# A change to a kernel

A Trainium2 kernel in Tile. Each change is traced through the code before it is run; then its result is given, and at the end why.

## The inputs

From the reference program:

~~~python
kernel_name = 'mk_conv_attn_hybrid_d2_conv_nchw256_8f0463'
~~~

The reference program's inputs, by name, type and shape:

~~~text
x: float32 [8, 256, 32, 32]
L0_conv_q_w: float32 [256, 256]
L0_conv_kv_w: float32 [512, 256]
L0_conv_proj_w: float32 [256, 256]
L0_conv_proj_b: float32 [256]
L0_conv_norm_w: float32 [256]
L0_conv_norm_b: float32 [256]
L0_conv_global_tokens: float32 [256]
L0_conv_ln1_w: float32 [1]
L0_conv_ln1_b: float32 [1]
L0_conv_gqk_w: float32 [512, 256]
L0_conv_gqk_b: float32 [512]
L0_conv_dconv_w: float32 [4, 256, 1, 3, 3]
L0_conv_dconv_b: float32 [4, 256]
L1_attn_Wq: float32 [256, 256]
L1_attn_bq: float32 [256]
L1_attn_Wk: float32 [256, 256]
L1_attn_bk: float32 [256]
L1_attn_Wv: float32 [256, 256]
L1_attn_bv: float32 [256]
L1_ffn_Wr: float32 [256, 8]
L1_ffn_br: float32 [8]
L1_ffn_W1: float32 [8, 256, 256]
L1_ffn_b1: float32 [8, 256]
L1_ffn_g1: float32 [8, 256]
L1_ffn_be1: float32 [8, 256]
L1_ffn_m1: float32 [8, 256]
L1_ffn_v1: float32 [8, 256]
L1_ffn_W2: float32 [8, 256, 256]
L1_ffn_b2: float32 [8, 256]
L1_ffn_g2: float32 [8, 256]
L1_ffn_be2: float32 [8, 256]
L1_ffn_m2: float32 [8, 256]
L1_ffn_v2: float32 [8, 256]
L1_ffn_Wo: float32 [8, 256, 256]
L1_ffn_bo: float32 [8, 256]
~~~

## The kernel

This version passes the check below. Parts that the changes do not touch are left out, as marked.

~~~python
from contextlib import ExitStack
from functools import partial
import concourse.bass as bass
import concourse.tile as tile
from concourse import mybir
from concourse._compat import with_exitstack
F32 = mybir.dt.float32
I32 = mybir.dt.int32
AF = mybir.ActivationFunctionType
ALU = mybir.AluOpType
AX = mybir.AxisListType
PSUM = bass.MemoryType.PSUM
DRAM = bass.MemoryType.DRAM
P = 128
C = 256
HW = 1024
HEADS = 8
DH = 32
SIDES = (32, 16, 11, 5)
OFFS = (0, 1024, 1280, 1401)
NK = 1426
NKC = 12
NT = NK - (NKC - 1) * P
# ... lines 24 to 28 left out
PACE1 = 2.0
CAP = (1.5, 1.5)
NEVER = 1e9
MARGIN = 1.5
AHEAD = {"DVE": 4.0, "ACT": 2.0, "POOL": 1.0, "SP": 10.0}
NEAR = {"DVE": 1.5, "ACT": 2.0, "POOL": 1.0, "SP": 10.0}
BUFS = {"sm": 2, "sx": 1}
AHEAD3 = 3
PACE2 = 8.0
NBOUND = 64
NSTAGED = 64
LIMIT = 1e12
KEY_CHUNKS = [(i * P, min(P, NK - i * P)) for i in range(NKC)]
KEY_SLICES = [(0, 512), (512, 512), (1024, 402)]
K_ID, K_GRP, K_ONE, K_S11, K_S5, K_HEAD, K_I32, K_SEL, K_END = 0, 128, 256, 384, 505, 530, 658, 690, 706
V_NW, V_NB, V_PB, V_GLO, V_GB, V_LW, V_LB, V_DW, V_DB, V_END = 0, 2, 4, 6, 8, 12, 13, 14, 86, 94
class Kit:
# ... lines 46 to 53 stand in the diff
        nc.vector.tensor_scalar(out, var, eps, None, ALU.add)
        nc.gpsimd.tensor_tensor(out, out, self.mhalf[: out.shape[0], 0:1].to_broadcast(out.shape), ALU.pow)
    def layernorm(self, src, dst, n, eps, work, psum, affine=None):
        nc = self.nc
        for s0 in range(0, n, 512):
            w = min(512, n - s0)
            a, d = src[:, :, s0 : s0 + w], dst[:, :, s0 : s0 + w]
            mean = self.tile(psum, [P, 512], "sm")
# ... lines 62 to 69 left out
            tiles = [(t, min(P, w - t)) for t in range(0, w, P)]
            full = sum(tw == P for _, tw in tiles)
            var = self.tile(psum, [P, 512], "sm")
            for i, (t, tw) in enumerate(tiles):
# ... lines 74 to 79 left out
            if full < len(tiles):
                tw = tiles[-1][1]
# ... lines 82 to 89 left out
            if full < len(tiles):
# ... lines 91 to 96 left out
            rb = self.tile(psum, [P, 512], "sm")
# ... lines 98 to 100 left out
            if full < len(tiles):
# ... lines 102 to 105 left out
            if affine is not None:
# ... lines 107 to 111 left out
def advance(gen, steps):
    for _ in range(steps):
        if next(gen, gen) is gen:
# ... lines 115 to 118 left out
def layer0_general(tc, kit, nb, x, t1, consts, consts8, vecs, q_t, kv_t, proj_t, gqk_t):
    nc = tc.nc
    T = kit.tile
    with ExitStack() as ctx:
        wp = ctx.enter_context(tc.tile_pool(name="w0", bufs=1))
        work = ctx.enter_context(tc.tile_pool(name="work0", bufs=1))
# ... lines 125 to 136 left out
        kit.inv = T(wp, [P, P], "inv")
# ... lines 138 to 143 left out
        pjw = weight(proj_t, "pjw", 256)
# ... lines 145 to 165 left out
        kaug = [T(wp, [P, NK], f"kaug{i}") for i in range(3)]
# ... lines 167 to 172 left out
        def project_and_convolve(b, m, acc):
            xp, c = xps[b], m % 2
            p = T(work, [P, NK], "p")
# ... lines 176 to 213 left out
        def prepare_keys(b):
# ... lines 215 to 238 left out
            xp = xps[b] = T(work, [P, 2, NK], "xp", bufs=2)
# ... lines 240 to 276 left out
            flat = xp[:, :, OFFS[3] : NK]
            nc.vector.tensor_tensor(flat, flat, con[:, None, K_S5 : K_S5 + 25].to_broadcast([P, 2, 25]), ALU.mult)
            yield
            acc = ks[b] = T(work, [P, 2, NK], "acc", bufs=3)
            for m in range(2):
                yield from project_and_convolve(b, m, acc)
            yield from kit.layernorm(acc, acc, NK, 1e-5, work, psum, (vec[:, V_NW:], vec[:, V_NB:]))
        def prepare_values(b):
            acc = vs[b] = T(work, [P, 2, NK], "acc", bufs=3)
            for m in range(2):
                yield from project_and_convolve(b, 2 + m, acc)
            yield from kit.layernorm(acc, acc, NK, 1e-5, work, psum, (vec[:, V_NW:], vec[:, V_NB:]))
# ... lines 289 to 306 left out
        def global_token(b):
            keys = ks[b]
            pg = T(work, [HEADS, NK], "p")
            for s0, w in KEY_SLICES:
                ps = T(psum, [P, 512], "sm")
                for c in range(2):
                    nc.tensor.matmul(
                        ps[:HEADS, :w], lhsT=glo[:, c, :], rhs=keys[:, c, s0 : s0 + w], start=c == 0, stop=c == 1
# ... lines 315 to 329 left out
            pt = T(work, [P, NKC * 8], "gpt")
            last, lw = (NKC - 1) * 8, KEY_CHUNKS[-1][1]
            nc.vector.tensor_copy(pt[:, :last], ps[:, :last])
            nc.vector.tensor_copy(pt[:lw, last:], ps[:lw, last : last + 8])
# ... lines 334 to 336 left out
            for kc, (k0, w) in enumerate(KEY_CHUNKS):
                nc.tensor.matmul(
                    ps[:HEADS, :C],
                    lhsT=pt[:w, kc * 8 : kc * 8 + 8],
# ... lines 341 to 344 left out
            own = T(work, [HEADS, C], "own")
            nc.vector.tensor_tensor(own, ps[:HEADS, :C], hmask, ALU.mult)
# ... lines 347 to 349 left out
            for c in range(2):
                nc.tensor.matmul(
                    ps[:, c : c + 1], lhsT=own[:, c * P : (c + 1) * P], rhs=kit.ones[:HEADS, 0:1], start=True, stop=True
# ... lines 353 to 380 left out
            wk = T(work, [P, 2, DH], "wk")
            nc.vector.tensor_tensor(
                wk,
# ... lines 384 to 390 left out
            nc.tensor.matmul(ps[:, :64], lhsT=head, rhs=wk.rearrange("p c w -> p (c w)"), start=True, stop=True)
            wa = T(work, [P, 2, DH], "wa")
            nc.vector.tensor_tensor(
                wa,
# ... lines 395 to 399 left out
            nc.vector.tensor_reduce(r, wa, AX.X, ALU.max)
            nc.vector.tensor_tensor(wa, wa, r.unsqueeze(2).to_broadcast([P, 2, DH]), ALU.subtract)
            nc.scalar.activation(wa, wa, AF.Exp)
            rs = T(work, [P, 2], "wars")
            nc.vector.tensor_reduce(rs, wa, AX.X, ALU.add)
            nc.vector.reciprocal(rs, rs)
            nc.vector.tensor_tensor(wa, wa, rs.unsqueeze(2).to_broadcast([P, 2, DH]), ALU.mult)
            bd = T(work, [P, 2, P], "bd")
            for c in range(2):
                nc.vector.tensor_tensor(
                    bd[:, c, :].rearrange("p (h w) -> p h w", h=4),
                    head.rearrange("p (h w) -> p h w", h=4),
                    wa[:, c : c + 1, :].to_broadcast([P, 4, DH]),
# ... lines 413 to 425 left out
            for c in range(2):
                nc.tensor.matmul(
                    ps[:, c * C : (c + 1) * C], lhsT=bdt[:, c, :], rhs=pjw[:, c, :], start=True, stop=True
# ... lines 429 to 454 left out
        def row_maxima(n):
            qa, ka = qaug[n], kaug[n % 3]
            mx = T(work, [P, 2, 8, 2], "mx")
            for qt in range(8):
                q = [qa[64 * j : 64 * j + DH, qt * P : (qt + 1) * P] for j in range(2)]
                k = [ka[64 * j : 64 * j + DH, :] for j in range(2)]
                ts = [T(psum, [P, HW], "sc") for _ in range(2)]
# ... lines 462 to 468 left out
                for j in range(2):
                    nc.tensor.matmul(t[:, j, : NK - HW], lhsT=q[j], rhs=k[j][:, HW:], start=True, stop=True)
                nc.vector.tensor_reduce(mx[:, :, qt, 1], t[:, :, : NK - HW], AX.X, ALU.max)
# ... lines 472 to 480 left out
        def attend(n, background, steps):
# ... lines 482 to 484 left out
            for half in range(2):
# ... lines 486 to 488 left out
                def values(kc, w, pt):
                    for j in range(2):
                        nc.tensor.matmul(
                            pv[64 * j : 64 * j + 64, :],
                            lhsT=vext[:w, kc, pair, j : j + 2, :].rearrange("p s d -> p (s d)"),
                            rhs=pt[:w, j, :],
# ... lines 495 to 497 left out
                for kc, (k0, w) in enumerate(KEY_CHUNKS):
# ... lines 499 to 504 left out
                    pt = T(work, [P, 2, 512], "pt", bufs=3)
                    nc.scalar.activation(pt[:w], t[:w], AF.Exp, scale=SCALE0)
                    if late is not None:
                        values(*late)
                    late = kc, w, pt
# ... lines 510 to 513 left out
        def finish(n, av):
            b, pair = divmod(n, 4)
            if pair == 0:
                atts[b] = T(work, [P, 2, HW], "att")
            if pair % 2 == 0:
                atts[b, "q"] = T(work, [P, 8, 4, DH], "attq")
            aq = atts[b, "q"]
            ps = T(psum, [P, 8, 4, DH], "sc")
            for qt in range(8):
                nc.tensor.transpose(
                    ps[:, qt].rearrange("p s d -> p (s d)"), av[:, qt * P : (qt + 1) * P], ident
                )
            r = T(work, [P, 8, 2], "attr")
            nc.vector.reciprocal(r, ps[:, :, 1:3, 0])
            a0 = 2 * (pair % 2)
            nc.vector.tensor_tensor(
                aq[:, :, a0 : a0 + 2, :], ps[:, :, 0::3, :], r.unsqueeze(3).to_broadcast([P, 8, 2, DH]), ALU.mult
            )
            if pair % 2:
                ps = T(psum, [P, HW], "sc")
                for qt in range(8):
                    nc.tensor.transpose(
                        ps[:, qt * P : (qt + 1) * P], aq[:, qt].rearrange("p s d -> p (s d)"), ident
                    )
                nc.scalar.copy(atts[b][:, pair // 2, :], ps)
            if pair < 3:
                return
            att, mt, xt = atts[b], mts.pop(b), xs.pop(b)
            for m in range(2):
                ps = T(psum, [P, HW], "sc")
                for half in range(2):
                    sl = slice(half * 512, half * 512 + 512)
                    for c in range(2):
                        nc.tensor.matmul(
                            ps[:, sl],
                            lhsT=mt[:, c, m * P : (m + 1) * P],
                            rhs=att[:, c, sl],
                            start=c == 0,
                            stop=c == 1,
                        )
                nc.vector.scalar_tensor_tensor(
                    xt[:, m, :], ps, vec[:, V_PB + m : V_PB + m + 1], xt[:, m, :], ALU.add, ALU.add
                )
            nc.gpsimd.dma_start(t1[b], xt)
            if b + 2 < nb:
                xs[b + 2] = load_x(b + 2)
# ... lines 560 to 568 left out
        for n in range(4 * nb):
# ... lines 570 to 578 left out
            if done is not None:
                finish(*done)
# ... lines 581 to 588 left out
        finish(*done)
class Flow:
# ... lines 591 to 607 left out
    def __init__(self, tc, kit):
        nc = tc.nc
        self.tc, self.kit = tc, kit
        self.now = dict.fromkeys(("PE", "DVE", "ACT", "POOL", "SP"), 0.0)
        self.last = {}
        self.ready, self.read, self.writer, self.reader, self.slots, self.open = {}, {}, {}, {}, {}, set()
        self.pe = self.Engine(self, "PE", nc.tensor)
        self.ve = self.Engine(self, "DVE", nc.vector)
        self.act = self.Engine(self, "ACT", nc.scalar)
        self.pool = self.Engine(self, "POOL", nc.gpsimd)
        self.sp = self.Engine(self, "SP", nc.sync)
        self.threads = []
        self.cut = {}
        self.also = {}
        self.tiled = None
        self.columns = False
# ... lines 624 to 632 stand in the diff
            self.open.add(t.name)
        return t
    def end(self, name):
        if name in self.open:
            return NEVER
        return max(self.ready.get(name, 0.0), self.read.get(name, 0.0))
    def free(self, tag):
        return min(map(self.end, self.slots.get(tag, [None]) + self.slots.get(self.also.get(tag), [])))
    def cost(self, engine, op, out, ins):
        n = 1
        for s in (out.shape if op != "bn_stats" else ins[0].shape)[1:]:
            n *= s
        if op == "tensor_reduce":
            n = 1
            for s in ins[0].shape[1:]:
# ... lines 648 to 655 left out
        psum = any(i.space == PSUM for i in ins)
        if engine == "ACT":
            return 0.15 + 0.00084 * n + 0.16 * any(i.free_size() == 1 for i in ins[1:])
# ... lines 659 to 669 left out
    def narrow(self, lhsT, rhs):
        return self.columns and self.tiled is not None and tuple(lhsT.shape) == (P, P) and rhs.free_size() >= P
    @staticmethod
    def tiling(ins):
        rows, columns = ins[0].shape[0], ins[0].shape[-1]
# ... lines 675 to 677 left out
    def note(self, engine, op, ins, args, kwargs):
        aps = [a for a in (*args, *kwargs.values()) if hasattr(a, "tensor") or hasattr(a, "space")]
        out = kwargs.get("out", args[0] if args else aps[0])
        srcs = [a for a in aps if a is not out]
        prev = self.last.get(engine)
        if prev is not None:
# ... lines 684 to 689 left out
        self.last[engine] = ins.ins.name
        start = self.now[engine]
        names = [n for a in srcs for n in self.keys(a)]
        outs = self.keys(out)
        for n in (*names, *outs):
            if self.writer.get(n) != engine:
                start = max(start, self.ready.get(n, 0.0))
        for o in outs:
            if self.reader.get(o, engine) != engine:
                start = max(start, self.read.get(o, 0.0))
# ... lines 700 to 709 left out
        self.now[engine] = end = start + cost
        lag = 0.15
        if "dma" in op:
            both = out.space == DRAM and srcs[0].space == DRAM
            size = 4e-3 * out.shape[0] * out.free_size() if out.space != DRAM else 4e-3 * srcs[0].shape[0] * srcs[0].free_size()
            lag = self.transfer(engine, end, size * (0.0054 if engine == "POOL" or both else 0.003))
        for n in {*outs, self.key(out)}:
            self.ready[n] = max(self.ready.get(n, 0.0), end + lag)
            self.writer[n] = "DMA" if "dma" in op else engine
        self.open.difference_update(names)
        for n in {*names, *map(self.key, srcs)}:
            self.read[n] = max(self.read.get(n, 0.0), end + lag)
# ... lines 722 to 734 left out
    def key(a):
        return a.tensor.name if hasattr(a, "tensor") else a.name
    def split(self, tile, *columns):
        name = self.key(tile)
# ... lines 739 to 741 left out
    def keys(self, a):
        name = self.key(a)
        cut = self.cut.get(name)
        if cut is None:
            return [name]
        return [f"{name}/{i}" for i in range(len(cut) - 1) if cut[i] < a.offset + a.free_size() and a.offset < cut[i + 1]]
    def spawn(self, gen, rank):
        thread = [gen, next(gen, None), rank]
        if thread[1] is not None:
# ... lines 751 to 753 left out
    def runnable(self, need, rank=0):
        engine, tiles, tag = need
        if engine is None:
            return tiles()
        at = max([self.ready.get(n, 0.0) for t in tiles for n in self.keys(t)], default=0.0)
        pe = self.now["PE"]
        if engine == "PE":
            until = max(pe, self.free("sc") - 0.5)
            slot = self.free(tag) if tag is not None else 0.0
            return (
                not self.closed
                and (self.credit[rank >= FILLER] > 0 or pe < until - 0.5)
                and at + MARGIN <= until
                and slot <= until
# ... lines 768 to 770 left out
    def resume(self, thread):
        pe = self.now["PE"]
        thread[1] = next(thread[0], None)
        if thread[1] is None:
            self.threads = [t for t in self.threads if t is not thread]
        self.credit[thread[2] >= FILLER] -= self.now["PE"] - pe
    def step(self, pace=None):
        self.closed = pace is None
        if pace is not None:
            for i in range(2):
                self.credit[i] = min(self.credit[i] + pace[i], CAP[i] * pace[i])
        while True:
            thread = next((t for t in self.threads if self.runnable(t[1], t[2])), None)
            if thread is None:
                return
            self.resume(thread)
    def finish(self, done):
        while not done():
            self.credit, self.closed = [1.0, 1.0], False
            thread = next((t for t in self.threads if t[1][0] is None and self.runnable(t[1])), None)
            self.resume(thread or min((t for t in self.threads if self.possible(t[1])), key=self.start))
    def start(self, thread):
        engine, tiles, tag = thread[1]
        at = max([self.ready.get(n, 0.0) for t in tiles for n in self.keys(t)], default=0.0)
        slot = self.free(tag) if tag is not None else 0.0
        return max(at, slot, self.now[engine]) + 0.3 * thread[2]
    def possible(self, need):
        return need[0] is not None and (need[2] is None or self.free(need[2]) < NEVER)
def attention(tc, kit, f, outer, ended, nb, consts, x, t1, t2, hn, bounds, vecs, q_t, kv_t, proj_t, gqk_t, wqk, wqkv, vecs1, w1_d, w1c, gate_d, wrc, vecs2, bnvec):
    nc = tc.nc
    with ExitStack() as ctx:
        l1, shared = outer
        wp = ctx.enter_context(tc.tile_pool(name="w0", bufs=1))
        work = ctx.enter_context(tc.tile_pool(name="work0", bufs=1))
        psum = ctx.enter_context(tc.tile_pool(name="psum0", bufs=1, space=PSUM))
        def T(pool, shape, tag, bufs=1):
            return f.tile(pool, shape, tag, bufs=bufs)
        def small():
            if f.also and f.free("sx") < min(map(f.end, f.slots.get("sm", [None]))):
# ... lines 810 to 812 left out
        f.slots["sx"] = [None]
# ... lines 814 to 832 left out
        pjw = T(l1, [P, 2, C], "p1", bufs=6)
        nc.scalar.dma_start(pjw, proj_t.rearrange("(k p) f -> p k f", p=P))
# ... lines 835 to 852 left out
        def rstd(out, var, eps, scale=1.0):
            f.ve.tensor_scalar(out, var, scale, eps, ALU.mult, ALU.add)
            f.pool.tensor_tensor(out, out, kit.mhalf[: out.shape[0], 0:1].to_broadcast(out.shape), ALU.pow)
        def mix():
# ... lines 857 to 875 left out
            wk = T(l1, [P, 2, DH], "p1", bufs=6)
            f.ve.tensor_tensor(
                wk,
# ... lines 879 to 882 left out
            yield pe(wk, tag="sm")
            ps = small()
            f.pe.matmul(ps[:, :64], lhsT=head, rhs=wk.rearrange("p c w -> p (c w)"), start=True, stop=True)
            yield ve(ps)
            wa = T(l1, [P, 2, DH], "p1", bufs=6)
            f.ve.tensor_tensor(
                wa,
# ... lines 890 to 893 left out
            r = T(wp, [P, 2], "war")
            f.ve.tensor_reduce(r, wa, AX.X, ALU.max)
            f.ve.tensor_tensor(wa, wa, r.unsqueeze(2).to_broadcast([P, 2, DH]), ALU.subtract)
            yield act(wa)
            f.act.activation(wa, wa, AF.Exp)
            yield ve(wa)
            rs = T(wp, [P, 2], "wars")
            f.ve.tensor_reduce(rs, wa, AX.X, ALU.add)
            f.ve.reciprocal(rs, rs)
            f.ve.tensor_tensor(wa, wa, rs.unsqueeze(2).to_broadcast([P, 2, DH]), ALU.mult)
            bd = T(l1, [P, 2, P], "rec1")
            for c in range(2):
                f.ve.tensor_tensor(
                    bd[:, c, :].rearrange("p (h w) -> p h w", h=4),
                    head.rearrange("p (h w) -> p h w", h=4),
                    wa[:, c : c + 1, :].to_broadcast([P, 4, DH]),
# ... lines 910 to 919 left out
            ps = small()
            for c in range(2):
                f.pe.matmul(
                    ps[:, c * C : (c + 1) * C], lhsT=bdt[:, c, :], rhs=pjw[:, c, :], start=True, stop=True
                )
            yield ve(ps)
            raw = T(l1, [P, 2, C], "s")
            f.ve.tensor_copy(raw, ps.rearrange("p (c q) -> p c q", c=2))
            for c in range(2):
                f.ve.tensor_scalar(mt[:, c, :], raw[:, c, :], vec[:, V_NW + c : V_NW + c + 1], None, ALU.mult)
            yield pe(raw, tag="sm")
            ps = small()
# ... lines 932 to 951 left out
        def pe(*tiles, tag=None):
            return "PE", tiles, tag
        def ve(*tiles):
            return "DVE", tiles, None
        def act(*tiles, tag=None):
            return "ACT", tiles, tag
        def pool(*tiles):
            return "POOL", tiles, None
        def sp(*tiles):
            return "SP", tiles, None
        def until(cond):
            return None, cond, None
# ... lines 964 to 966 left out
        def maps(xp):
            for m in (2, 3, 0, 1):
                c = m % 2
                yield until(
                    lambda: read[0] >= len(todo) - 1 and len(todo) < (3 + 2 * max(freed[0], 2) if freed[0] else 5)
                )
                p = pmaps[len(todo) % 2]
                acc = T(work, [P, NK], "acc", bufs=3)
                for s0, w in KEY_SLICES:
                    if s0 >= HW:
                        yield until(lambda: len(done) >= len(todo) - 1)
# ... lines 978 to 998 left out
                            )
                todo.append((c, p, acc))
        def windows(tap, n):
            dy, dx = tap // 3 - 1, tap % 3 - 1
            return dy, dx, max(0, -dy), n - max(0, dy), max(0, -dx), n - max(0, dx)
        pmaps = [T(work, [P, NK], f"p{i}") for i in range(2)]
        for t in pmaps:
            f.split(t, 512, HW)
        first, large, whole, pooled, asked = {}, [], [], [], []
        def first_diagonals():
            middle = T(l1, [P, 2, P], "rec1")
# ... lines 1010 to 1017 left out
        def first_maps(xp):
            for m in range(4):
                if m < 2:
                    p = T(work, [P, 4, 512], "pt", bufs=6).rearrange("p j q -> p (j q)")
                    acc = T(l1, [P, NK], "v") if m else T(work, [P, NK], "kn", bufs=3)
                else:
                    p = pmaps[m - 2]
                    acc = T(work, [P, NK], "acc", bufs=3)
                for t in (p, acc):
                    if t is not p or m < 2:
                        f.split(t, 512, HW)
                first[m] = p, acc
            for m, s0 in [(m, s0) for g in (0, 2) for s0 in (0, 512) for m in (g, g + 1)] + [(m, HW) for m in range(4)]:
                if s0 == HW:
                    yield until(lambda: pooled)
                w = min(512, NK - s0)
# ... lines 1034 to 1058 left out
                if (m, s0) == (3, 512):
                    large.append("maps")
# ... lines 1061 to 1063 left out
        def first_keys(half):
            n = SIDES[0]
            middle, rest = first["diag"]
            for m in range(2):
# ... lines 1068 to 1072 left out
                for i, tap in enumerate((4, 0, 1, 2, 3, 5, 6, 7, 8)):
                    dy, dx, y0, y1, x0, x1 = windows(tap, n)
                    y0, y1 = max(y0, 16 * half), min(y1, 16 * half + 16)
                    f.pe.matmul(
                        pout[:, y0 - 16 * half : y1 - 16 * half, x0:x1],
                        lhsT=rest[:, 8 * m + i - 1, :] if i else middle[:, m, :],
                        rhs=pin[:, y0 + dy : y1 + dy, x0 + dx : x1 + dx],
                        start=i == 0,
                        stop=i == 8,
                    )
                f.act.activation(acc[:, half * 512 : half * 512 + 512], ps, AF.Identity, bias=db(m, 0))
            large.append(("keys", half))
        def taps(c, s, p, acc, base=0):
            n, o = SIDES[s], OFFS[s]
            pin = p[:, o - base : o - base + n * n].rearrange("p (h w) -> p h w", h=n)
            pout = acc[:, o : o + n * n].rearrange("p (h w) -> p h w", h=n)
            for tap in range(9):
# ... lines 1090 to 1097 left out
        def first_taps():
            for m in (2, 3):
                yield until(lambda: "maps" in large)
                yield from taps(m - 2, 0, *first[m])
                large.append(("values", m))
                read[0] += 1
            yield until(lambda: whole)
# ... lines 1105 to 1110 left out
        def convolve():
            for m in range(4, 4 * nb):
                yield until(lambda: len(todo) > m)
# ... lines 1114 to 1118 left out
        def statistics(st, n, eps, mean=None):
            var = T(l1, [P, n], f"var{n}")
            dev = T(l1, [P, n], f"dev{n}")
            if mean is not None:
# ... lines 1123 to 1130 left out
        def by_tokens(accs, dst, k0):
# ... lines 1132 to 1149 left out
            for u, (_, w) in enumerate(chunks):
# ... lines 1151 to 1157 left out
            for u, (_, w) in enumerate(chunks):
# ... lines 1159 to 1204 left out
        def prepare(b):
            if b:
                yield until(lambda: len(asked) == 4)
# ... lines 1208 to 1237 left out
            xl = T(work, [P, 2, NK - HW], "xl")
# ... lines 1239 to 1274 left out
        def fetch_queries():
            for b in range(1, nb):
                for c in range(2):
                    yield until(lambda: made[0] > b and turn[0] >= 2 * b - 1 + c)
                    q = qs[b, c] = T(work, [P, HW], "q", bufs=2)
                    f.sp.dma_start(q, hn[b][:, c])
        def value_tokens(b, g):
            if b == 0:
                yield until(lambda: {("values", 2), ("values", 3)}.issubset(large) if g < 2 else {2, 3}.issubset(whole))
# ... lines 1284 to 1292 left out
        def key_tokens(b, g):
            if b == 0:
                yield until(lambda: ("keys", g) in large if g < 2 else {0, 1}.issubset(whole))
# ... lines 1296 to 1299 left out
            for c in range(2):
                if g == 0:
                    yield until(lambda: turn[0] >= 2 * b - 2 + c)
                    ks[b, c] = T(work, [P, NK], "kn", bufs=3)
# ... lines 1304 to 1306 left out
                for u, (_, tw) in enumerate(KEY_CHUNKS[4 * g : 4 * g + 4]):
# ... lines 1308 to 1310 left out
        def keys_and_values(b):
            yield until(lambda: b == 0 or len(done) >= 4 * b + 2 and turn[0] >= 2 * b - 2)
# ... lines 1313 to 1315 left out
            if b:
                yield until(lambda: len(vts[b]) == 3)
                freed[0] += 1
                yield until(lambda: len(done) >= 4 * b + 4)
            for g in range(3):
                yield from key_tokens(b, g)
            if b == 0:
                yield until(lambda: len(vts[b]) == 3)
                freed[0] += 1
            freed[0] += 1
        def scores(b, c, sl, kc):
# ... lines 1327 to 1331 left out
            pt = T(work, [P, 4, 512], "pt", bufs=6)
            f.act.activation(pt[:w], t[:w], AF.Exp, scale=SCALE0)
            return pt
        def values(b, c, kc, pt, pv):
            w = KEY_CHUNKS[kc][1]
            for j in range(4):
                h = 4 * c + j
                f.pe.matmul(
                    pv[DH * j : DH * j + DH, :],
                    lhsT=vts[b][kc // 4][:w, kc % 4, h * DH : (h + 1) * DH],
                    rhs=pt[:w, j, :],
# ... lines 1343 to 1345 left out
        def tail_scores(b):
            t = T(psum, [P, 4, 512], "sc")
            for j in range(4):
                r = slice(DH * j, DH * j + DH)
                for u in range(4):
                    c, half = divmod(u, 2)
                    f.pe.matmul(
                        t[DH * u : DH * u + DH, j, :],
                        lhsT=ks[b, c][r, NK - DH :],
# ... lines 1355 to 1375 left out
        def add(kc, pt, into):
            w = KEY_CHUNKS[kc][1]
            f.pool.dma_start(
                out=into[:w].rearrange("p j q -> p (j q)"), in_=pt[:w].rearrange("p j q -> p (j q)"), accum_op=ALU.add
            )
        def sums(n, pairs):
            for i in range(1, NKC // 2):
                yield until(lambda: len(pairs) > i)
                for j in range(0, 4, 2):
                    s = pairs[0][:, j : j + 2, :]
                    yield ve(s, pairs[i])
                    f.ve.tensor_tensor(s, s, pairs[i][:, j : j + 2, :], ALU.add)
            yield until(lambda: normalised[0] == n)
            yield pe(pairs[0], tag="sm")
            total = small()
            for j in range(4):
                f.pe.matmul(
                    total[DH * j : DH * j + DH, :], lhsT=kit.ones[:, :DH], rhs=pairs[0][:, j, :], start=True, stop=True
                )
            return total
        def normalise(b, c, sl, total, n):
            att = atts[b, c][:, sl]
            rec = T(work, [P, 512], "rec")
            turned = rec.rearrange("p (j i) -> p j i", i=DH)
            yield ve(total)
# ... lines 1401 to 1404 left out
            f.ve.transpose(turned, one.to_broadcast([P, 16, DH]))
            f.ve.tensor_tensor(att, att, rec, ALU.mult)
            yield act(rec)
            f.act.activation(rec, rec, AF.Copy, accum_out=lo[:, column[n] : column[n] + 1])
        def project(b):
            if b == nb - 1:
                last = T(work, [P, 2, HW], "pt", bufs=6)
                f.sp.dma_start(last, x[b].rearrange("(k p) n -> p k n", p=P))
            for m in range(2):
                for half in range(2):
                    sl = slice(half * 512, half * 512 + 512)
                    xt = last[:, m, sl] if b == nb - 1 else T(work, [P, 512], "xr")
# ... lines 1417 to 1425 left out
                    else:
                        yield act(ps)
                        f.act.activation(xt, ps, AF.Identity, bias=bias[:, m : m + 1])
                        yield pool(xt)
                        f.pool.dma_start(out=t1[b][:, m, sl], in_=xt, accum_op=ALU.add)
            if b == nb - 1:
                f.sp.dma_start(t1[b], last)
            projected[0] += 1
        def scale_tokens(src, n):
            tiles = n // P
            st = T(l1, [P, tiles, 6], f"st{tiles}")
            for g in range(0, tiles, 2):
                yield pe(src, tag="sm")
# ... lines 1439 to 1447 left out
            r = statistics(st, tiles, 1e-5)
            for g in range(0, tiles, 4):
                m = min(4, tiles - g)
# ... lines 1451 to 1467 left out
        def layer1():
            for b in range(nb):
                yield until(lambda: projected[0] > b and ready)
# ... lines 1471 to 1473 left out
                yield until(lambda: written[0] >= 4 * b)
# ... lines 1475 to 1485 left out
                for n in range(4):
# ... lines 1487 to 1501 left out
                    p1 = []
                    for g in range(4):
                        yield until(lambda: 16 * b + 4 * n + g < 4 * taken[0] + 6)
# ... lines 1505 to 1516 left out
                        p1.append(T(l1, [P, 2, C], "p1", bufs=6))
                        f.act.activation(p1[g], ps.rearrange("p (u c) -> p u c", u=2), AF.Exp, scale=SCALE1)
                    probabilities.append((b, q, p1, v))
        def outputs():
            for i in range(4 * nb):
                yield until(lambda: len(probabilities) > i)
                b, q, p1, v = probabilities[i]
                yield until(lambda: scaled[0] >= i - 1)
# ... lines 1525 to 1527 left out
                yield ve(*p1[:2])
                f.ve.tensor_tensor(s, p1[0], p1[1], ALU.add)
                for g in range(2, 4):
                    yield ve(p1[g])
                    f.ve.tensor_tensor(s, s, p1[g], ALU.add)
# ... lines 1533 to 1542 left out
                yield pe(*p1, v, tag="sm")
                ps = small()
                for m in range(2):
                    for kc in range(8):
                        if kc % 4 == 0 and (m or kc):
                            yield pe()
                        f.pe.matmul(
                            ps[:, m * C : (m + 1) * C],
                            lhsT=v[:, kc, m * P : (m + 1) * P],
                            rhs=p1[kc // 2][:, kc % 2, :],
                            start=kc == 0,
                            stop=kc == 7,
                        )
                taken[0] += 1
                yield ve(ps, rec)
                m2 = ps.rearrange("p (m q) -> p m q", m=2)
                f.ve.tensor_tensor(m2, m2, rec[:, None, :].to_broadcast([P, 2, C]), ALU.mult)
                for m in range(2):
                    f.ve.scalar_tensor_tensor(res[:, m, :], m2[:, m, :], gb[:, m : m + 1], res[:, m, :], ALU.add, ALU.add)
                f.sp.dma_start(t2[b][:, :, q], res)
# ... lines 1563 to 1570 left out
        def centred(cm, src, width, dst):
            yield pe(src, cm, tag="sm")
            ps = small()
            for m in range(2):
                for k in range(2):
                    f.pe.matmul(
                        ps[:, m * width : (m + 1) * width],
                        lhsT=cm[:, k, m * P : (m + 1) * P],
# ... lines 1579 to 1584 left out
        def weights1():
            raw = T(l1, [P, 2, 512], "y")
            f.sp.dma_start(raw, wqk)
            wvr = T(l1, [P, 2, C], "p1", bufs=6)
            f.sp.dma_start(wvr, wqkv.rearrange("(k p) f -> p k f", p=P)[:, :, 2 * C :])
            cm = T(l1, [P, 2, C], "p1", bufs=6)
            bqkv = T(wp, [P, 6], "bqkv")
            f.sp.dma_start(bqkv, vecs1)
            for k in range(2):
                for m in range(2):
                    f.ve.tensor_scalar(
                        cm[:, k, m * P : (m + 1) * P], ident, float(k == m), 1.0 / C, ALU.mult, ALU.subtract
# ... lines 1597 to 1609 left out
            g = T(l1, [P, 2, C], "p1", bufs=6)
            f.ve.tensor_copy(g, ps.rearrange("p (m f) -> p m f", m=2))
            yield from centred(cm, g, C, gw)
# ... lines 1613 to 1632 left out
            yield from centred(cm, u0, 1, gu.unsqueeze(2))
            yield from centred(cm, wvr, C, wv)
# ... lines 1635 to 1648 left out
            for e in range(NE):
# ... lines 1650 to 1653 left out
                yield from centred(cm, we, C, wc)
                f.sp.dma_start(w1c[:, e], wc)
            wr = T(wp, [P, 2, NE], "wr")
            f.sp.dma_start(wr, gate_d[:, : 2 * NE].rearrange("p (k e) -> p k e", k=2))
            wrs = T(wp, [P, 2, NE], "wrs")
            yield from centred(cm, wr, NE, wrs)
            f.sp.dma_start(wrc, wrs)
            ready.append(True)
        gw, wv = (T(l1, [P, 2, C], tag) for tag in ("gw", "wv"))
        ready = []
        gu, gb = (T(l1, [P, 2], tag) for tag in ("gu", "bv"))
        mt = T(wp, [P, 2, C], "mt")
        bias = T(wp, [P, 2], "mtb")
        def unit(b, c, sl, n, pairs):
            total = yield from sums(n, pairs)
# ... lines 1669 to 1673 left out
        f.spawn(chain(*map(keys_and_values, range(nb))), 2)
# ... lines 1675 to 1677 left out
        f.spawn(chain(*map(prepare, range(nb))), 4)
        f.finish(lambda: key_parts[0] > 0)
# ... lines 1680 to 1692 left out
        pts = {}
        for i in range(len(steps) + 1):
            if i < len(steps):
                b, c, half, kc = steps[i]
                sl = slice(half * 512, half * 512 + 512)
                if kc % 4 == 0:
                    f.finish(lambda: key_parts[0] > 3 * b + kc // 4)
                if (half, kc) == (0, 0):
                    f.finish(lambda: (b, c) in qs and (b or (c, 0) in asked))
# ... lines 1702 to 1705 left out
                if b == 0 and kc == 0:
                    f.finish(lambda: (c, half) in asked)
                if kc == NKC - 1:
                    f.finish(lambda: key_parts[0] > 3 * b + 2 and (b, 1) in qs and (b or len(asked) == 4))
                    tail_scores(b)
                else:
                    pts[i] = scores(b, c, sl, kc)
                f.step()
            if i and steps[i - 1][3] < NKC - 1:
                b1, c1, half1, kc1 = steps[i - 1]
                if kc1 == 0:
                    pv = T(psum, [P, 512], "pv")
                    pairs = []
                    sl1 = slice(half1 * 512, half1 * 512 + 512)
                    f.spawn(unit(b1, c1, sl1, units, pairs), 0)
                    units += 1
                f.finish(lambda: kc1 // 4 in vts[b1])
                values(b1, c1, kc1, pts[i - 1], pv)
                if kc1 % 2:
                    add(kc1, pts.pop(i - 1), pts[i - 2])
                    pairs.append(pts.pop(i - 2))
                if kc1 == NKC - 2:
                    u = 2 * c1 + half1
                    tail_values(b1, u, pv)
                    pairs.append(pts.pop(i - 1))
                    tail_add(u, pairs[-1])
                    f.finish(lambda: projected[0] >= b1)
# ... lines 1733 to 1736 left out
        f.finish(lambda: projected[0] == nb)
        f.also.clear()
        f.finish(lambda: f.free("sx") < NEVER)
def layer1_general(tc, kit, nb, t1, t2, hn, wqkv, vecs1):
    nc = tc.nc
    T = kit.tile
    with ExitStack() as ctx:
        wp = ctx.enter_context(tc.tile_pool(name="w1", bufs=1))
        work = ctx.enter_context(tc.tile_pool(name="work1", bufs=1))
# ... lines 1746 to 1753 left out
        kit.inv = T(wp, [P, P], "inv")
# ... lines 1755 to 1772 left out
        for b in range(nb):
# ... lines 1774 to 1823 left out
            def transposed(qt, p, pt):
# ... lines 1825 to 1827 left out
                nc.scalar.copy(pt[:, :, (qt % 2) * P : (qt % 2 + 1) * P], ps)
            def output(q2, pt):
                ps = T(psum, [P, 2, C], "pv")
                for m in range(2):
                    for kc in range(8):
                        nc.tensor.matmul(
                            ps[:, m, :],
                            lhsT=v[:, kc, m * P : (m + 1) * P],
                            rhs=pt[:, kc, :],
# ... lines 1837 to 1846 left out
            for qt in range(8):
                ahead = probabilities(qt + 1) if qt < 7 else None
                if qt % 2 == 0:
                    pt = T(work, [P, 8, C], "pt", bufs=2)
                transposed(qt, p, pt)
                if late is not None:
                    output(*late)
                    late = None
                if qt % 2:
                    late = qt // 2, pt
# ... lines 1857 to 1861 left out
def experts(tc, kit, nb, t2, hn, h2d, w1c, w2_d, wo_d, bnvec, bo_d, gate_d, wrc, consts8, gtd, out, f, outer, ended, early):
    with ExitStack() as ctx:
        l1, shared = outer
        wp = ctx.enter_context(tc.tile_pool(name="w2", bufs=1))
        work = ctx.enter_context(tc.tile_pool(name="work2", bufs=1))
        psum = ctx.enter_context(tc.tile_pool(name="psum2", bufs=1, space=PSUM))
        wg = early.enter_context(tc.tile_pool(name="wg", bufs=1, side="right"))
        T = f.tile
        xs = {}
        def load(tile_i):
            half, b = divmod(tile_i, nb)
            f.finish(lambda: ended[0] > b)
# ... lines 1874 to 1959 left out
        def loaded(i):
            tile_i, e, _, _ = where(i)
# ... lines 1962 to 1965 left out
        def first(i):
            tile_i, e, _, _ = where(i)
# ... lines 1968 to 1987 left out
        def products(banks, w, s, h, t, begin, end):
# ... lines 1989 to 1997 left out
            ):
                f.pe.matmul(
# ... lines 2000 to 2002 left out
                    start=begin and (end or place == 0),
                    stop=end and (begin or place == 1 or bank == 1),
                )
        def sums(banks, tag, bufs):
# ... lines 2007 to 2010 left out
            p1 = T(work, [P, 1, C], "p1c", bufs=2)
            f.act.activation(p1[:, 0, :], banks[1][:, :C], AF.Copy)
            flush()
            f.ve.tensor_tensor(c[:, 0::2, :], p1.to_broadcast([P, 2, C]), p26, ALU.add)
# ... lines 2015 to 2018 left out
        late, stored, made = [], set(), set()
# ... lines 2020 to 2022 left out
        def layer7(e, w, s, src, t, first, tag, bufs, then):
            banks = [bank() for _ in range(4)]
# ... lines 2025 to 2031 left out
        def first7(i):
            tile_i, e, _, _ = where(i)
# ... lines 2034 to 2046 left out
        def second(i, staged):
            _, e, _, _ = where(i)
# ... lines 2049 to 2088 left out
        for _ in range(NE):
# ... lines 2090 to 2094 left out
        f.finish(lambda: gated)
# ... lines 2096 to 2106 left out
        def weigh(i, eng=f.ve):
            tile_i, e, _, _ = where(i)
# ... lines 2109 to 2182 left out
):
    nc = tc.nc
    nb = x.shape[0]
    kit = Kit(nc)
    T = kit.tile
# ... lines 2188 to 2191 left out
    kit.ident = con[:, K_ID : K_ID + P]
    kit.ones = con[:, K_ONE : K_ONE + P]
    kit.mhalf = T(cpool, [P, 1], "mhalf")
    nc.vector.memset(kit.mhalf, -0.5)
    t1, t2, hn = ([T(dram, [P, 2, HW], f"{name}_{b}") for b in range(nb)] for name in ("t1", "t2", "hn"))
# ... lines 2197 to 2204 left out
    last = partial(experts, tc, kit, nb, t2, hn, h2d, w1c, w2_d, wo_d, bnvec, bo_d, gate_d, wrc, consts8, gtd, out)
    with ExitStack() as early:
        l1 = early.enter_context(tc.tile_pool(name="l1", bufs=1, side="right"))
        shared = early.enter_context(tc.tile_pool(name="psum_l1", bufs=1, space=PSUM, side="right"))
# ... lines 2209 to 2214 left out
        last(f, (l1, shared), ended, early)
    check(tc, kit, bounds, flag)
    bad = nc.values_load(flag[0:1, 0:1].bitcast(I32), min_val=0, max_val=0x7FFFFFFF)
    with tc.If(bad > 0):
        layer0_general(tc, kit, nb, x, t1, consts, consts8, vecs0, q_t, kv_t, proj_t, gqk_t)
        layer1_general(tc, kit, nb, t1, t2, hn, wqkv, vecs1)
        with ExitStack() as early:
            l1 = early.enter_context(tc.tile_pool(name="l1g", bufs=1, side="right"))
            shared = early.enter_context(tc.tile_pool(name="psum_l1g", bufs=1, space=PSUM, side="right"))
            last(Flow(tc, kit), (l1, shared), [nb], early)
def check(tc, kit, bounds, flag):
    nc = tc.nc
    T = kit.tile
# ... lines 2228 to 2257 left out
def _layout(i):
# ... lines 2259 to 2280 left out
    arrays = {
        "x": x.reshape(x.shape[0], C, HW),
# ... lines 2283 to 2314 left out
~~~

## The check

Each version is built for the chip and then run in the instruction-level simulator with its race detector on. The run must end, and the outputs must be finite and agree with the reference within bounds. A version can fail by a data race, a semaphore race, a deadlock, NaN or inf, wrong values, a read of memory that it has not written, or a refusal by the build. The simulator fills memory that was never written with NaN and refuses most reads of bytes that still belong to an earlier tile. Tile gives a tile its slot at its first write; tiles of one tag take their slots in the order in which the code first writes them, while other ready work may be reordered; a deadlock over slots is found when the kernel is built.

## Change 1, to the kernel above

~~~diff
--- before.py
+++ after.py
@@ -46,8 +46,10 @@
     def __init__(self, nc):
         self.nc = nc
         self.n = 0
-    def tile(self, pool, shape, tag, bufs=None):
+    def tile(self, pool, shape, tag, bufs=None, slot=None):
         self.n += 1
+        if slot is not None:
+            return pool.tile(shape, F32, tag=f"{tag}.{slot}", name=f"{tag}_{self.n}", bufs=1)
         return pool.tile(shape, F32, tag=tag, name=f"{tag}_{self.n}", bufs=bufs)
     def rstd(self, out, var, eps):
         nc = self.nc
@@ -624,9 +626,9 @@
         self.left, self.served = [0.0, 0.0], 0.0
         self.credit, self.port = [0.0, 0.0], 0.0
     def tile(self, pool, shape, tag, bufs=1):
-        t = self.kit.tile(pool, shape, tag, bufs=bufs)
         slots = self.slots.setdefault(tag, [None] * bufs)
         i = min(range(bufs), key=lambda i: self.end(slots[i]))
+        t = self.kit.tile(pool, shape, tag, slot=i if bufs > 1 else None)
         self.ready[t.name] = self.end(slots[i])
         slots[i] = t.name
         if tag in BUFS:
~~~

### Trace

1. The hunks, in order.
- `Kit.tile` gains `slot=None`. With a slot it makes a tile of tag `f"{tag}.{slot}"` with `bufs=1`; without one it acts as before.
- `Flow.tile` moves the allocation below the choice of `i` and passes `slot=i if bufs > 1 else None`. Touched tags are those with `bufs > 1`, in the printed lines: `p1` (6), `pt` (6), `acc` and `kn` (3), `q` (2), `p1c` (2), and `sm` if it is opened with two.

2. Names and space. `t` is still assigned before `self.ready[t.name]`, and `slots[i]` is read before being overwritten. With bufs=1 `slot` is None and `Kit.tile` receives `bufs=None`, so the pool default applies. The printed pools `l1`, `w0`, `work0` and `psum0` all have `bufs=1`, so `rec1` or `sc` keeps one slot. Six tags of one buffer take no more than six slots sized to the tag's largest tile. This closes.

3. What `i` means. `i = min(range(bufs), key=lambda i: self.end(slots[i]))`, where `end` is `max(self.ready.get(name, 0.0), self.read.get(name, 0.0))`, or NEVER for an open name. It knows only accesses already emitted. Tags outside BUFS get no protection visible in the printed part: a tile that will be read later still has a finite end. Before, a wrong `i` spoiled only an estimate, because the pool took any released slot of the tag. Now it names the memory. Question: can `i` name a tile with reads still to come?

4. `pt` in the main loop, calling the tiles of one unit A0, A1, and so on. At i=0 A0 is made, at i=1 A1. At i=2, after `scores` makes A2, `values` reads A1 and `add(kc1, pts.pop(i - 1), pts[i - 2])` emits the accumulating DMA from A1 into A0. A1 is then dead; `pairs.append(pts.pop(i - 2))` keeps A0 as `pairs[0]`.

5. Times left by that DMA. In `note`, the output gets `self.ready[n] = max(..., end + lag)` and the source `self.read[n] = max(..., end + lag)`, with the same `end` and `lag`. Earlier PE reads of both end sooner unless the unseen transfer gives a short lag; a full transfer is 4e-3 * 128 * 2048 * 0.0054, about 5.7. So dead A1 and live A0 get equal ends, and `min` returns the lower index whichever tile that is. Nothing prefers the dead one.

6. A middle trip. A2 and A3 follow, and at i=4 A3 is added into A2. By i=6 six tiles A0 to A5 have been made: A1 and A3 are dead, A0, A2, A4 and A5 are live. A0 gets a later end only once `sums` emits `f.ve.tensor_tensor(s, s, pairs[i]...)`, which yields on `pairs[1]` = A2, ready 5.7 or more after the DMA issued at i=4. An exp costs 0.15 + 0.00084 * 2048, about 1.9, so two trips cover about 3.8. The DVE rule for running early is left out, so whether A0 has been touched is open for this trip. If not, the tie of step 5 can give A6 the slot of A0. The same tie recurs for each pair and unit; earlier use by `first_maps` permutes indices.

7. Consequence of such a choice. A6's first write is the exp on ACT, and it waits for A0's release, hence for A0's last read: the matmul `rhs=pairs[0][:, j, :]` in `sums`, emitted after `len(pairs) > i` up to i=5, so after pairs from A8 and A10. Those are written by later exps. ACT is strict FIFO as the Trainium skill's PSUM page states, and `note` records `self.last[engine] = ins.ins.name` beside omitted lines. The unit needs more tiles while A0 is held; if ACT keeps emitted order, A6 waits on A0, A0 on A10, and A10 follows A6: a cycle.

8. `p1`: `pjw` is loaded early and read only late in `mix`; `wvr` is loaded at the start of `weights1` and read after `centred` has run for g and u0. Meanwhile `wk`, `wa`, `cm` and `g` take slots. An untouched loaded tile holds a low end, while a tile just finished holds a high one, so the seventh allocation favours a tile still needed. Here the choice can be wrong without any tie. Which allocations stand between is partly left out.

9. Could stale data be read instead? Tile tracks the tiles and a release waits on all accessors, so a bad choice costs waiting, not corruption. No race or semaphore edit arises from the diff.

10. The remaining risk is an order over slots that cannot be met: the model's oldest end is not a released tile, in `pt` by a tie and in `p1` by long-idle operands. Omitted pacing lines leave some chance that every choice lands on a dead tile. The forecast is a deadlock found at the build.

Verdict before the run: it deadlocks (chance of passing: 21 in 100).

### Result

The version deadlocked.

~~~text
DeadlockException: Deadlock detected!
Tile xi_230_508 (needed by I-509, InstDMACopy from kernel.py::599) is waiting for a slot of tag 'xi' of pool 'work0' (bufs=1); all of that tag's slots are held by xi_162_238.
Tile pt_194_320 (needed by I-358, InstActivation from kernel.py::599) is waiting for a slot of tag 'pt.0' of pool 'work0' (bufs=1); all of that tag's slots are held by pt_192_318.
Tile sm_210_375 (needed by I-376, InstMatmult from kernel.py::599) is waiting for a slot of tag 'sm.0' of pool 'psum_l1' (bufs=1); all of that tag's slots are held by sm_206_355.
If the tiles on a line above must be live at the same time, raise bufs= for their tag or give some of them another tag.
  line 2313, in kernel: with tile.TileContext(nc) as tc:
~~~

## Why change 1 failed

Another version passed the same check. Against the failing version (the hunks that bear on the fault; 11 others are left out):

~~~diff
--- before.py
+++ after.py
@@ -32,6 +32,7 @@
 MARGIN = 1.5
 AHEAD = {"DVE": 4.0, "ACT": 2.0, "POOL": 1.0, "SP": 10.0}
 NEAR = {"DVE": 1.5, "ACT": 2.0, "POOL": 1.0, "SP": 10.0}
+OWN = {"pt", "p1"}
 BUFS = {"sm": 2, "sx": 1}
 AHEAD3 = 3
 PACE2 = 8.0
@@ -619,6 +620,7 @@
         self.pool = self.Engine(self, "POOL", nc.gpsimd)
         self.sp = self.Engine(self, "SP", nc.sync)
         self.threads = []
+        self.held = set()
         self.cut = {}
         self.also = {}
         self.tiled = None
@@ -627,13 +629,20 @@
         self.credit, self.port = [0.0, 0.0], 0.0
     def tile(self, pool, shape, tag, bufs=1):
         slots = self.slots.setdefault(tag, [None] * bufs)
-        i = min(range(bufs), key=lambda i: self.end(slots[i]))
-        t = self.kit.tile(pool, shape, tag, slot=i if bufs > 1 else None)
+        own = tag in OWN
+        i = min((i for i in range(bufs) if slots[i] not in self.held), key=lambda i: self.end(slots[i]))
+        t = self.kit.tile(pool, shape, tag, bufs=bufs, slot=i if own else None)
+        if own:
+            self.held.add(t.name)
         self.ready[t.name] = self.end(slots[i])
         slots[i] = t.name
         if tag in BUFS:
             self.open.add(t.name)
         return t
+    def drop(self, *tiles):
+        self.held.difference_update(map(self.key, tiles))
+    def vacant(self, tag):
+        return any(name not in self.held for name in self.slots.get(tag, [None]))
     def end(self, name):
         if name in self.open:
             return NEVER
@@ -1083,6 +1094,8 @@
                         stop=i == 8,
                     )
                 f.act.activation(acc[:, half * 512 : half * 512 + 512], ps, AF.Identity, bias=db(m, 0))
+                if ("keys", 1 - half) in large:
+                    f.drop(p)
             large.append(("keys", half))
         def taps(c, s, p, acc, base=0):
             n, o = SIDES[s], OFFS[s]
~~~

`Flow.tile` gives a new tile `self.ready[t.name] = self.end(slots[i])`, and an empty slot's `end` is 0. Outside BUFS, a tile allocated into an empty slot but not yet accessed therefore ties with the other empty slots, and `min` returns the lowest index again. In the message, pt_192_318 and pt_194_320 are two apart in both counters. That fits the two `p` of `first_maps` for m 0 and 1, with a `kn` tile between and no instruction, so both get `pt.0`.

Both must be live: the loop writes (0,0), (1,0), (0,512), (1,512), and `first_keys` reads them later. I-358 waits for pt_192's release, which needs writes and reads emitted afterwards. I-358 is probably the evacuation of sm_206_355, so that tile stays held and I-376 cannot write sm_210_375. With ACT kept in emitted order, the (0,512) copy that would complete pt_192 stalls behind I-358, closing the cycle. The xi line is likely a consequence.

Before the change, tag `pt` had six interchangeable slots, so a wrong `i` cost only an estimate. The repair skips names in `self.held`, adds each `OWN` tile at allocation, releases `p` in `first_keys` with `f.drop(p)`, and returns the other tags to the pool. This cures the collision. The deciding rule comes from the code; the message confirms the shared slot.

On a chip. The build stops while the instructions are being ordered, so no program exists and nothing reaches a chip.

The trace in hindsight. The outcome was reached partly by a wrong cause. Step 3 had the principle, that `end` knows only emitted accesses, but step 6 decided on a tie at A6 in the main loop. The message shows a collision already between two neighbouring allocations, likely in `first_maps`; by the code both find ends of 0. Step 6's "earlier use by `first_maps` permutes indices" passes over the fault: both of its `pt` tiles take index 0. Steps 4, 5 and 7 recount correctly, as do the figures (5.66 for the transfer in step 5, 1.87 for the exp in step 6), but the message does not report their cycle. Steps 6, 7 and 8 lean on left-out pacing or allocations. The message does not report step 8's `p1` fault either; the passing version lists `p1` in `OWN`, so `held` guards it too. Step 8 is wrong that it takes a seventh allocation and no tie: `pjw` is loaded by `nc.scalar.dma_start`, outside `f`, so in the printed lines `note` never sees the load, its end does not rise, and it can tie with the empty slots at the very next `p1` allocation. The result settles the doubt in step 10 that every choice might land on a dead tile.

To carry over. When a bookkeeping estimate starts to choose the physical slot, take two allocations in a row with no access between them, and check that the first already counts as occupied.
